# Convolution, layer norm, masked attention and top-4 routed mixture of experts

A Trainium2 kernel in raw Bass, and a series of changes to it. Each change is traced through the code, then its result is given.

The kernel runs a software pipeline over eight batches: step `s` does front work on batch `s + 2`, row maxima on batch `s + 1`, attention on batch `s` and routing on batch `s - 1`. Every engine runs the same list from `steps`, partly as literal steps and partly as a register loop, and semaphores with counts that grow with `s` order the engines. Normalised rows alternate between `n2s[0]` and `n2s[1]`, while `xT` and `row_i` are single buffers; the two `work` banks are shared according to `PLAN`. Routing computes row numbers on the Vector engine, then Pool scatters the rows by indirect DMA and Sync stores the rows for the shared expert. After the steps, the slots of expert rows are loaded, run through gated experts and scattered back, and the results are stored.

## The inputs

The reference program's inputs, by name, type and shape:

~~~text
x: float32 [8, 375, 128]
L0_tok_W: float32 [256, 640]
L0_tok_b: float32 [256]
L0_tok_gamma: float32 [256]
L0_tok_beta: float32 [256]
L0_tok_running_mean: float32 [256]
L0_tok_running_var: float32 [256]
L0_attn_attn_W: float32 [256, 768]
L0_attn_attn_b: float32 [768]
L0_attn_out_W: float32 [256, 256]
L0_attn_out_b: float32 [256]
L0_ffn_gate_w: float32 [16, 256]
L0_ffn_w1: float32 [16, 128, 256]
L0_ffn_w3: float32 [16, 128, 256]
L0_ffn_w2: float32 [16, 256, 128]
L0_ffn_sw1: float32 [128, 256]
L0_ffn_sw3: float32 [128, 256]
L0_ffn_sw2: float32 [256, 128]
~~~

## The kernel

This version passes the check below. Parts that the changes do not touch are left out, as marked.

~~~python
from contextlib import ExitStack
import numpy as np
import concourse.bass as bass
from concourse import mybir
B, T_IN, FEAT = 8, 375, 128
CONTEXT = 5
T = T_IN - (CONTEXT - 1)
D = 256
KC = D // 128
NT = -(-T // 128)
TP = NT * 128
ROWS = [min(128, T - 128 * t) for t in range(NT)]
H, HS = 16, 16
HH = H // 2
GROUPS = H // 4
PARTS = 3
Q_PART = [0, 0, 0, 1, 1, 2]
K_PART = [0, 1, 2, 0, 1, 0]
SROWS = HS * len(Q_PART)
XROWS = SROWS + PARTS
E, HID, TOPK = 16, 128, 4
N_WEIGHTS = 5
NE = E + 1
PICKS = TOPK + 1
C_EXPERT, C_WEIGHT, C_PLACE, C_OUTSIDE = D, D + PICKS, D + 2 * PICKS, D + 3 * PICKS
ROW = D + 3 * PICKS + 1
REGION = B * T + 128
MAX_TILES = (B * T * TOPK + E * 127) // 128
TILES_OF_ONE = -(-B * T // 128)
SLOTS = MAX_TILES + TILES_OF_ONE
DEEP = 8
OCTETS = -(-SLOTS // DEEP)
SHARED_OCTETS = TILES_OF_ONE // DEEP
EPS = 1e-5
NEG = -1.0e30
ROUTE_OPS = 13
VW = 32
# ... lines 38 to 41 left out
ALU = mybir.AluOpType
ACT = mybir.ActivationFunctionType
AX = mybir.AxisListType
WORK = ([("conv", 0, "F"), ("rt", 0, "R"), ("conv", 1, "F"), ("rt", 1, "R"), ("conv", 2, "F"), ("onorm", 0, "E"), ("lg", 0, "R")]
# ... lines 46 to 48 left out
PER_BATCH = {"conv": NT, "n1t": NT, "qk": 4, "v": NT, "onorm": GROUPS, "ot": KC, "mt": 2, "out": NT,
             "rt": KC, "lg": 1, "rk": 1}
AHEAD = {"F": 2, "M": 1, "E": 0, "R": -1}
def stages(s):
    return {"F": s + 2 < B, "M": 0 <= s + 1 < B, "E": 0 <= s < B, "R": 0 <= s - 1 < B}
# ... lines 54 to 64 left out
PLAN = work_plan()
# ... lines 66 to 68 left out
def build(nc, xT_d, convw_d, vec_d, qkb_d, wqkv_d, wo_d, gate_d, w13_d, w2_d, out_d):
    with ExitStack() as ctx:
        def sb(name, shape, dt=F32):
            return ctx.enter_context(nc.sbuf_tensor(name, shape, dt))
        def ps(name):
            return ctx.enter_context(nc.psum_tensor(name, [128, 2, 512], F32))
        def sem(name):
            return ctx.enter_context(nc.semaphore(name))
        qk_scratch = nc.dram_tensor("qk_scratch", (2, 2, PARTS, 128, T), BF16, kind="Internal").ap()
        expert_rows = nc.dram_tensor("expert_rows", (NE * REGION + 128, ROW), F32, kind="Internal").ap()
        results = nc.dram_tensor("results", (B * T * PICKS, D), F32, kind="Internal").ap()
# ... lines 80 to 95 left out
        V = [sb(f"V{p}", [128, NT, H, VW]) for p in range(2)]
# ... lines 97 to 140 left out
        def sbe(name, shape, dt=F32):
            return early.enter_context(nc.sbuf_tensor(name, shape, dt))
# ... lines 143 to 156 left out
        P = sbe("P", [128, 8, 2, T])
# ... lines 158 to 207 left out
        evac = {name: sem(f"{name}_evacuated") for name in PER_BATCH}
        def wait(eng, s, value):
            if not isinstance(value, int) or value > 0:
                eng.wait_ge(s, value)
        def wait_apart(eng, s, value):
            wait(eng, s, value)
            if not isinstance(value, int):
                eng.sem_inc(waited, 1)
        def plan(s, name, k):
            return PLAN[s if isinstance(s, int) else 1, name, k]
        def steps(eng, step):
            step(-2, 0, True, False, False, False)
            step(-1, 1, True, True, False, False)
            step(0, 0, True, True, True, False)
            step(1, 1, True, True, True, True)
            with eng.Fori(1, (B - 2) // 2) as pair:
                step(2 * pair, 0, True, True, True, True)
                step(2 * pair + 1, 1, True, True, True, True)
            step(B - 2, 0, False, True, True, True)
            step(B - 1, 1, False, False, True, True)
            step(B, 0, False, False, False, True)
        def octets(eng, octet):
            octet(0, DEEP, True, False)
            with eng.Fori(1, OCTETS - 1) as q:
                octet(q, DEEP, False, False)
            octet(OCTETS - 1, SLOTS - DEEP * (OCTETS - 1), False, True)
        block = ctx.enter_context(nc.Block())
        @block.sync
        def _(sp):
            sp.dma_start(vec[:].rearrange("p a d -> p (a d)"), vec_d.partition_broadcast(128)).then_inc(vec_in, 16)
            for dst, src in ((convw, convw_d), (wqkv, wqkv_d), (qkb, qkb_d), (wo, wo_d), (gate, gate_d)):
                sp.dma_start(dst[:], src).then_inc(const_in, 16)
            def step(s, p, F, M, X, R):
                f, m = s + 2, s + 1
                if F:
                    wait_apart(sp, conv_ready, NT * f)
                    sp.dma_start(xT[:], xT_d[bass.ds(f, 1)].rearrange("a p t -> (a p) t")).then_inc(x_in, 16)
                for half in range(2):
                    if M:
                        wait_apart(sp, evac["mt"], 2 * m + half + 1)
                        for i in range(PARTS):
                            sp.dma_start(Qs[1 - p][SROWS + i:SROWS + i + 1, half * HH:(half + 1) * HH, 0:T],
                                         nmT[i * HH:(i + 1) * HH, 0:T]).then_inc(nmax_in[half], 16)
                    if F:
                        wait_apart(sp, parts_ready, 4 * f + 2 * half + 2)
                        wait_apart(sp, stack_in[half], 16 * 12 * f)
                        sp.dma_start(qk_scratch[half].rearrange("q a p t -> p q a t"),
                                     qkp[:, :, :, half, :]).then_inc(qk_stored[half], 16)
                        if X:
                            wait_apart(sp, ex_ready, H * s + (half + 1) * HH)
                        wait_apart(sp, qk_stored[half], 16 * (f + 1))
                        for qk, (stack, part) in enumerate(((Qs, Q_PART), (Ks, K_PART))):
                            for c in range(len(part)):
                                sp.dma_start(stack[p][HS * c:HS * (c + 1), half * HH:(half + 1) * HH, 0:T],
                                             qk_scratch[half, qk, part[c]].rearrange("(h d) t -> d h t", d=HS)
                                             ).then_inc(stack_in[half], 16)
                if X and not M:
                    sp.wait_ge(v_mm_ready, NT * B)
                    sp.wait_ge(parts_ready, 4 * B)
                    sp.wait_ge(resid_ready, NT * B)
                    for half in range(2):
                        sp.wait_ge(qk_stored[half], 16 * B)
                    sp.wait_ge(n2_ready, NT * (B - 1))
                    for c in range(KC):
                        sp.dma_start(w13[:, c], w13_d[:, c]).then_inc(w_in, 16)
                    sp.wait_ge(ex_ready, H * (B - 1))
                    sp.dma_start(w2[:], w2_d).then_inc(w_in, 16)
                if R:
                    wait_apart(sp, position_ready, s)
                    for t in range(NT):
                        sp.dma_start(expert_rows[bass.ds(T * (s - 1) + 128 * t, ROWS[t])], n2s[1 - p][0:ROWS[t], t, :]
                                     ).then_inc(shared_sent, 16)
            sp.wait_ge(pad_const, 5)
            for row in (B * T, NE * REGION):
                sp.dma_start(expert_rows[row:row + 128], padding[:]).then_inc(pad_sent, 16)
            steps(sp, step)
            slot_regs = [sp.alloc_register(f"row{u}") for u in range(DEEP)]
            region_regs = [sp.alloc_register(f"region{e}") for e in range(E)]
            sp.wait_ge(shared_sent, 16 * NT * B)
            sp.wait_ge(pad_sent, 16 * 2)
            sp.wait_ge(pv_ready, GROUPS * B)
            sp.wait_ge(masked, H * B)
            def load_slot(q, u, row, first):
                j = DEEP * q + u
                if not first:
                    wait_apart(sp, rowt_ready, j - DEEP + 1)
                    wait_apart(sp, place_ready, j - DEEP + 1)
                sp.dma_start(rows[:, u, :], expert_rows[bass.ds(row, 128)]).then_inc(rows_in[u], 16)
            def octet(q, n):
                sp.load(slot_regs[0:n], slot_row_i[0:1, bass.ds(DEEP * q, n)])
                for u in range(n):
                    load_slot(q, u, sp.snap(slot_regs[u], min_val=0, max_val=NE * REGION), False)
# ... lines 300 to 303 left out
            for e in range(E):
                row = sp.snap(region_regs[e], min_val=0, max_val=NE * REGION)
                sp.dma_start(expert_rows[bass.ds(row, 128)], padding[:]).then_inc(pad_sent, 16)
            for q in range(1, SHARED_OCTETS):
                for u in range(DEEP):
# ... lines 309 to 317 left out
            def load(b, t):
                sp.dma_start(yc[0:ROWS[t], t, :], results[bass.ds(PICKS * (T * b + 128 * t), PICKS * ROWS[t])]
                             .rearrange("(p k) d -> p (k d)", k=PICKS)).then_inc(yc_in[t], 16)
            def store(b, t):
                wait_apart(sp, total_ready, NT * b + t + 1)
                sp.dma_start(out_d[bass.ds(T * b + 128 * t, ROWS[t])], total[0:ROWS[t], t, :]).then_inc(out_sent[t], 16)
# ... lines 324 to 334 left out
        def _(pe):
# ... lines 336 to 342 left out
                def bank(name, k):
                    b, was = plan(s, name, k)
                    if was is not None:
                        wait(pe, evac[was[0]], PER_BATCH[was[0]] * (s + was[2]) + was[1] + 1)
                    return work[:, b, :]
# ... lines 348 to 382 left out
                def transpose_raw(g):
                    w = bank("onorm", g)
                    pe.wait_ge(raw_ready, GROUPS * s + g + 1)
                    for t in range(NT):
                        mm = pe.transpose(w[:, 128 * t:128 * (t + 1)], oT_raw[:, g % 2, 128 * t:128 * (t + 1)], ident[:])
                    mm.then_inc(rawt_ready, 1)
# ... lines 389 to 396 left out
                def transpose_n1(t):
                    w = bank("n1t", t)
                    pe.wait_ge(n1_ready, NT * f + t + 1)
                    for c in range(KC):
                        mm = pe.transpose(w[:, 128 * c:128 * c + ROWS[t]], n1[0:ROWS[t], t, 128 * c:128 * (c + 1)],
                                          ident[0:ROWS[t], 0:ROWS[t]])
                    mm.then_inc(n1t_ready, 1)
# ... lines 404 to 412 left out
                def project_v(t):
                    w = bank("v", t)
                    for c in range(KC):
                        mm = pe.matmul(w[0:ROWS[t], 0:D], n1T[:, c, 128 * t:128 * t + ROWS[t]], wqkv[:, c, 2, :],
                                       start=(c == 0), stop=(c == KC - 1))
                    mm.then_inc(v_mm_ready, 1)
                def transpose_maxima(half):
                    w = bank("mt", half)
                    pe.wait_ge(nm_chain, 8 * m + 4 * half + 4)
                    for t in range(NT):
                        mm = pe.transpose(w.bitcast(BF16)[0:PARTS * HH, 128 * t:128 * (t + 1)],
                                          nm_parts[:, t, :, :].rearrange("p a h -> p (a h)"), ident_bf[:])
                    mm.then_inc(nmt_ready, 1)
                def transpose_o(c):
                    w = bank("ot", c)
                    if c == 0:
                        pe.wait_ge(evac["onorm"], GROUPS * (s + 1))
                    for t in range(NT):
                        mm = pe.transpose(w[:, 128 * t:128 * (t + 1)], o[:, t, 128 * c:128 * (c + 1)], ident[:])
                    mm.then_inc(ott_ready, 1)
# ... lines 433 to 440 left out
                def transpose_n2(c):
                    w = bank("rt", c)
                    pe.wait_ge(n2_ready, NT * s)
                    for t in range(NT):
                        mm = pe.transpose(w[:, 128 * t:128 * t + ROWS[t]], n2s[1 - p][0:ROWS[t], t, 128 * c:128 * (c + 1)],
                                          ident[0:ROWS[t], 0:ROWS[t]])
                    mm.then_inc(n2t_ready, 1)
# ... lines 448 to 512 left out
            steps(pe, step)
            pe.wait_ge(evac["rk"], B)
            pe.wait_ge(mxb_done, H * B)
            pe.transpose(mx[0:NE, 0, 0:128], next_row[:], ident[:]).then_inc(rows_no_ready, 1)
# ... lines 517 to 526 left out
            def transpose_rows(q, u):
                j = DEEP * q + u
                pe.wait_ge(rows_in[u], 16 * (q + 1))
                wait(pe, rowT_copied, j - 1)
                for c in range(KC):
                    mm = pe.transpose(work[:, u % 2, 128 * c:128 * (c + 1)], rows[:, u, 128 * c:128 * (c + 1)], ident[:])
                mm.then_inc(rowt_ready, 1)
            def hidden_units(j, u, e):
                pe.wait_ge(rowT_copied, j + 1)
                wait(pe, hidden_ready, j - 1)
                for c in range(KC):
                    mm = pe.matmul(ex[:, u % 2, 0:2 * HID], rowsT[:, u % 2, 128 * c:128 * (c + 1)],
                                   w13[:, c, bass.ds(e, 1), :].rearrange("p a h -> p (a h)"), start=(c == 0), stop=(c == KC - 1))
                mm.then_inc(hid_ready, 1)
            def transpose_hidden(j, u):
                pe.wait_ge(hidden_ready, j + 1)
                wait(pe, hiddenT_copied, j - 1)
                pe.transpose(mx[:, u % 2, 0:128], hidden[:, u % 2, :], ident[:]).then_inc(hiddent_ready, 1)
            def expert_out(j, u, e):
                pe.wait_ge(hiddenT_copied, j + 1)
                wait(pe, y_scaled, j - 1)
                pe.matmul(pv[:, u % 2, 0:D], hiddenT[:, u % 2, :], w2[:, bass.ds(e, 1), :].rearrange("p a d -> p (a d)"),
                          start=True, stop=True).then_inc(y_ready, 1)
            def octet(q, n, first, last):
                pe.load(expert_regs, slot_expert_i[0:1, bass.ds(DEEP * q, DEEP + 2)])
                expert = [pe.snap(reg, min_val=0, max_val=NE - 1) for reg in expert_regs]
                for u in range(n):
                    j = DEEP * q + u
                    if not (last and u == n - 1):
                        transpose_rows(q + (u + 1) // DEEP, (u + 1) % DEEP)
                    hidden_units(j, u, expert[u + 2])
                    if not (first and u < 1):
                        transpose_hidden(j - 1, u - 1)
                    if not (first and u < 2):
                        expert_out(j - 2, u - 2, expert[u])
                if last:
                    transpose_hidden(SLOTS - 1, n - 1)
                    expert_out(SLOTS - 2, n - 2, expert[n])
                    expert_out(SLOTS - 1, n - 1, expert[n + 1])
            transpose_rows(0, 0)
            octets(pe, octet)
        @block.scalar
        def _(act):
            act.wait_ge(prep, 1)
            def step(s, p, F, M, X, R):
                f, m = s + 2, s + 1
                def bank(name, k):
                    return work[:, plan(s, name, k)[0], :]
                def exponentials(h):
                    act.wait_ge(ex_ready, H * s + h + 1)
                    if h >= 8:
                        act.wait_ge(pv_ready, GROUPS * s + h // 4 - 1)
                    nc.scalar.activation(P[:, h % 8, :, :], ex[:, :, 0:T], ACT.Exp).then_inc(exp_done, 1)
                def copy_raw(g):
                    act.wait_ge(pv_ready, GROUPS * s + g + 1)
                    nc.scalar.activation(oT_raw[:, g % 2, 0:T], pv[:, g % 2, 0:T], ACT.Copy).then_inc(raw_ready, 1)
                def copy_n1T(t):
                    act.wait_ge(n1t_ready, NT * f + t + 1)
                    w = bank("n1t", t).rearrange("p (c n) -> p c n", n=128)
                    nc.scalar.activation(n1T[:, :, 128 * t:128 * t + ROWS[t]], w[:, 0:KC, 0:ROWS[t]],
                                         ACT.Copy).then_inc(evac["n1t"], 1)
                def first_part(u):
                    half, qk = u // 2, u % 2
                    act.wait_ge(qk_ready, 4 * f + u + 1)
                    wait(act, qk_stored[half], 16 * f)
                    nc.scalar.activation(qkp[:, qk, 0, half, :], bank("qk", u)[:, 0:T], ACT.Identity,
                                         bias=qkb[:, qk, half:half + 1]).then_inc(p1_ready, 1)
                def second_part(u):
                    half, qk = u // 2, u % 2
                    act.wait_ge(evac["qk"], 4 * f + u + 1)
                    nc.scalar.activation(qkp[:, qk, 1, half, :], r1[:, u % 2, :], ACT.Copy).then_inc(p2_done, 1)
                def copy_maxima(half):
                    act.wait_ge(nmt_ready, 2 * m + half + 1)
                    wait(act, nmax_in[1 - half], 16 * PARTS * (m + half))
                    nc.scalar.activation(nmT[:, 0:T], bank("mt", half).bitcast(BF16)[0:PARTS * HH, 0:T],
                                         ACT.Copy).then_inc(evac["mt"], 1)
                def copy_oT(c):
                    act.wait_ge(ott_ready, KC * s + c + 1)
                    nc.scalar.activation(oT[:, c, :], bank("ot", c)[:, 0:TP], ACT.Copy).then_inc(evac["ot"], 1)
                def copy_n2T(c):
                    act.wait_ge(n2t_ready, KC * (s - 1) + c + 1)
                    nc.scalar.activation(n2T[:, c, 0:T], bank("rt", c)[:, 0:T], ACT.Copy).then_inc(evac["rt"], 1)
                def choice_exponentials():
                    act.wait_ge(margin_ready, s)
                    nc.scalar.activation(e4[:], e4[:], ACT.Exp).then_inc(e4_ready, 1)
                for h in range(H):
                    if X:
                        exponentials(h)
                    if R and 2 <= h < 2 + KC:
                        copy_n2T(h - 2)
                    if R and h == 9:
                        choice_exponentials()
                    if F and 6 <= h < 9:
                        copy_n1T(h - 6)
                    if M and h == 9:
                        copy_maxima(0)
                    if F and h in (10, 11):
                        first_part(h - 10)
# ... lines 625 to 640 left out
            steps(act, step)
            act.wait_ge(table_ready, 2)
            def copy_rowsT(j, u):
                act.wait_ge(rowt_ready, j + 1)
                wait(act, hid_ready, j - 1)
                nc.scalar.activation(rowsT[:, u % 2, :], work[:, u % 2, 0:D], ACT.Copy).then_inc(rowT_copied, 1)
            def octet(q, n, first, last):
                for u in range(n):
                    j = DEEP * q + u
                    if not (last and u == n - 1):
                        copy_rowsT(j + 1, u + 1)
                    act.wait_ge(hid_ready, j + 1)
                    wait(act, hidden_ready, j - 1)
                    nc.scalar.activation(silu[:, u % 2, :], ex[:, u % 2, 0:HID], ACT.Silu).then_inc(silu_ready, 1)
            copy_rowsT(0, 0)
            octets(act, octet)
        @block.vector
        def _(dve):
# ... lines 659 to 669 left out
            nc.vector.tensor_scalar(wqkv[:, :, 0, :], wqkv[:, :, 0, :], HS ** -0.5, None, ALU.mult)
            nc.vector.tensor_scalar(qkb[:, 0, :], qkb[:, 0, :], HS ** -0.5, None, ALU.mult).then_inc(prep, 1)
            dve.wait_ge(pool_const, 8)
            dve.wait_ge(route_init, 15)
            nc.vector.tensor_copy(ident_bf[:], ident[:]).then_inc(dve_const, 1)
            nc.vector.tensor_tensor(bn_scale[:], gamma, bn_scale[:], ALU.mult).then_inc(dve_const, 1)
# ... lines 676 to 679 left out
            def step(s, p, F, M, X, R):
                f, m = s + 2, s + 1
                def bank(name, k):
                    return work[:, plan(s, name, k)[0], :]
                def maxima(h):
                    dve.wait_ge(mxa_ready, H * m + h + 1)
                    nc.vector.tensor_reduce(nmax[:, 2, h:h + 1], mx[:, 0, 0:T], AX.X, ALU.max, negate=True).then_inc(mxa_done, 1)
                    dve.wait_ge(mxb_ready, H * m + h + 1)
                    nc.vector.tensor_reduce(nmax[:, 0, h:h + 1], mx[:, 1, 0:128], AX.X, ALU.max, negate=True)
                    nc.vector.tensor_reduce(nmax[:, 1, h:h + 1], mx[:, 1, 128:384], AX.X, ALU.max, negate=True).then_inc(mxb_done, 1)
# ... lines 690 to 698 left out
                def ln1_stats(t):
# ... lines 700 to 704 left out
                    dve.wait_ge(ln_chain, 3 * n + 2)
                    nc.vector.tensor_scalar(mv[0:ROWS[t], t, 1:2], mv[0:ROWS[t], t, 1:2], EPS, None, ALU.add).then_inc(ln_chain, 1)
                def ln1_norm(t):
                    n = NT * f + t
                    dve.wait_ge(rstd_ready, n + 1)
                    nc.vector.tensor_scalar(n1[0:ROWS[t], t, :], hcur[0:ROWS[t], t, :], mv[0:ROWS[t], t, 0:1],
                                            rstd[0:ROWS[t], t:t + 1], ALU.subtract, ALU.mult).then_inc(n1_ready, 1)
                def residue(u):
                    half, qk = u // 2, u % 2
                    dve.wait_ge(p1_ready, 4 * f + u + 1)
                    wait(dve, parts_ready, 4 * f + u - 1)
                    nc.vector.scalar_tensor_tensor(out=r1[:, u % 2, :], in0=bank("qk", u)[:, 0:T], scalar=qkb[:, qk, half:half + 1],
                                                   in1=qkp[:, qk, 0, half, :], op0=ALU.add, op1=ALU.subtract
                                                   ).then_inc(evac["qk"], 1)
                def values(t):
                    dve.wait_ge(v_mm_ready, NT * f + t + 1)
                    if X and t == 0:
                        dve.wait_ge(pv_ready, GROUPS * (s + 1))
                    r = ROWS[t]
                    nc.vector.tensor_tensor(V[p][0:r, t, :, 0:HS], bank("v", t)[0:r, 0:D].rearrange("p (h d) -> p h d", h=H),
                                            v_b[0:r].rearrange("p (h d) -> p h d", h=H), ALU.add).then_inc(evac["v"], 1)
                def split_maxima(half):
                    n = 8 * m + 4 * half
                    src = nmax[:, :, half * HH:(half + 1) * HH]
                    dve.wait_ge(mxa_done, H * m + (half + 1) * HH)
                    dve.wait_ge(mxb_done, H * m + (half + 1) * HH)
                    wait(dve, nmt_ready, 2 * m + half)
                    nc.vector.tensor_copy(nm_parts[:, :, 0, :], src).then_inc(nm_chain, 1)
                    dve.wait_ge(nm_chain, n + 1)
# ... lines 734 to 738 left out
                def normalise(g):
                    dve.wait_ge(rawt_ready, GROUPS * s + g + 1)
                    if g:
                        dve.wait_ge(evac["onorm"], GROUPS * s + g)
                    w = bank("onorm", g)[:, 0:TP].rearrange("p (t j e) -> p t j e", t=NT, j=4)
                    nc.vector.reciprocal(rden[:], w[:, :, :, HS]).then_inc(rden_ready, 1)
                    dve.wait_ge(rden_ready, GROUPS * s + g + 1)
                    for t in range(NT):
                        last = nc.vector.tensor_tensor(
                            o[:, t, 64 * g:64 * (g + 1)].rearrange("p (j d) -> p j d", j=4), w[:, t, :, 0:HS],
                            rden[:, t, :].unsqueeze(2).to_broadcast([128, 4, HS]), ALU.mult)
                    last.then_inc(evac["onorm"], 1)
                def residual(t):
                    r, n = ROWS[t], NT * s + t
                    row = resid[0:r, bass.ds(n, 1), :].rearrange("p a d -> p (a d)")
                    dve.wait_ge(out_ready, n + 1)
                    nc.vector.tensor_tensor(row, bank("out", t)[0:r, 0:D], row, ALU.add).then_inc(evac["out"], 1)
                    wait_apart(dve, evac["out"], n + 1)
                    nc.vector.bn_stats(stats2[0:r, t, :], row).then_inc(ln2_chain, 1)
                    wait_apart(dve, ln2_chain, 3 * n + 1)
                    nc.vector.bn_aggr(mv2[0:r, t, :], stats2[0:r, t, :]).then_inc(ln2_chain, 1)
                    dve.wait_ge(ln2_chain, 3 * n + 2)
                    nc.vector.tensor_scalar(mv2[0:r, t, 1:2], mv2[0:r, t, 1:2], EPS, None, ALU.add).then_inc(ln2_chain, 1)
                def ln2_norm(t):
                    r, n = ROWS[t], NT * s + t
                    dve.wait_ge(rstd2_ready, n + 1)
                    nc.vector.tensor_scalar(n2s[p][0:r, t, 0:D], resid[0:r, bass.ds(n, 1), :].rearrange("p a d -> p (a d)"),
                                            mv2[0:r, t, 0:1], rstd2[0:r, t:t + 1],
                                            ALU.subtract, ALU.mult).then_inc(n2_ready, 1)
                def after(k):
                    dve.wait_ge(rt_chain, ROUTE_OPS * (s - 1) + k)
                def route_logits():
                    nc.vector.tensor_scalar(n2s[1 - p][:, :, C_PLACE:C_PLACE + PICKS], n2s[1 - p][:, :, C_PLACE:C_PLACE + PICKS], float(2 * PICKS * T), None,
                                            ALU.add).then_inc(rt_chain, 1)
                    dve.wait_ge(logits_ready, s)
                    nc.vector.tensor_copy(logit[:].rearrange("p t e -> p (t e)"), bank("lg", 0)[:, 0:NT * E]).then_inc(evac["lg"], 1)
                def route_top():
                    wait_apart(dve, evac["lg"], s)
                    for t in range(NT):
                        last = nc.vector.max(top8[:, t, :], logit[:, t, :])
                    last.then_inc(rt_chain, 1)
                def route_index():
                    wait_apart(dve, rt_chain, ROUTE_OPS * (s - 1) + 2)
                    for t in range(NT):
                        last = nc.vector.max_index(idx8[:, t, :], top8[:, t, :], logit[:, t, :])
                    last.then_inc(rt_chain, 1)
                    nc.vector.tensor_tensor(e4[:], top8[:, :, 0:TOPK], top8[:, :, 0:1].to_broadcast([128, NT, TOPK]),
                                            ALU.subtract).then_inc(margin_ready, 1)
                def route_onehot():
                    after(3)
                    nc.vector.tensor_copy(idxf[:], idx8[:, :, 0:TOPK]).then_inc(rt_chain, 1)
                    nc.vector.tensor_copy(n2s[1 - p][:, :, C_EXPERT:C_EXPERT + TOPK], idx8[:, :, 0:TOPK]).then_inc(rt_chain, 1)
                    after(5)
                    nc.vector.tensor_tensor(onehot[:], iota_e[:].unsqueeze(1).to_broadcast([128, NT * TOPK, E]),
                                            idxf[:].rearrange("p t k -> p (t k)").unsqueeze(2).to_broadcast([128, NT * TOPK, E]),
                                            ALU.is_equal).then_inc(rt_chain, 1)
                def route_chosen():
                    after(6)
                    nc.vector.tensor_reduce(position[:], onehot[:].rearrange("p (t k) e -> p t e k", k=TOPK),
                                            AX.X, ALU.add).then_inc(rt_chain, 1)
                    after(7)
                    nc.vector.tensor_copy(chosen[:], position[:]).then_inc(chosen_ready, 1)
# ... lines 801 to 808 left out
                def route_positions():
                    w = bank("rk", 0)
                    dve.wait_ge(ranks_ready, s)
                    dve.wait_ge(chosen_ready, s)
                    nc.vector.tensor_tensor(position[:], w[:, 0:NT * E].rearrange("p (t e) -> p t e", t=NT),
                                            next_row[:, 1:NE].unsqueeze(1).to_broadcast([128, NT, E]), ALU.add).then_inc(rt_chain, 1)
                    after(11)
                    nc.vector.tensor_tensor(next_row[:, 1:NE], next_row[:, 1:NE], w[:, NT * E:(NT + 1) * E],
                                            ALU.add).then_inc(evac["rk"], 1)
                    nc.vector.tensor_tensor(picked[:].rearrange("p (t k) e -> p t k e", k=TOPK),
                                            onehot[:].rearrange("p (t k) e -> p t k e", k=TOPK),
                                            position[:].unsqueeze(2).to_broadcast([128, NT, TOPK, E]), ALU.mult).then_inc(rt_chain, 1)
                    after(12)
                    nc.vector.tensor_reduce(row_f[:], picked[:], AX.X, ALU.add).then_inc(rt_chain, 1)
                    after(13)
                    wait(dve, rows_sent, 16 * NT * TOPK * (s - 1))
                    wait(dve, shared_sent, 16 * NT * (s - 1))
                    nc.vector.tensor_copy(row_i[:], row_f[:]).then_inc(position_ready, 1)
                ROUTE = {6: route_logits, 7: route_top, 8: route_index, 9: route_onehot, 10: route_chosen, 11: route_weights,
                         13: route_positions}
                for h in range(H):
                    if M:
                        maxima(h)
                    if R and h in ROUTE:
                        ROUTE[h]()
                    if F and 2 <= h < 5:
                        conv_evac(h - 2)
                    if F and 3 <= h < 6:
                        ln1_stats(h - 3)
# ... lines 838 to 872 left out
            dve.wait_ge(tb_chain, 1)
            nc.vector.tensor_scalar(needs[:], tile_start[:], count[:, 0:1], None, ALU.is_lt).then_inc(tb_chain, 1)
            dve.wait_ge(tb_chain, 2)
            nc.vector.tensor_reduce(tiles[:], needs[:], AX.X, ALU.add).then_inc(tb_chain, 1)
# ... lines 877 to 880 left out
            dve.wait_ge(tb_chain, 5)
            nc.vector.tensor_scalar(past[:], slot_no[:], last_slot[:, 0:1], None, ALU.is_ge).then_inc(tb_chain, 1)
            nc.vector.memset(slot_expert_i[:, 0:2], 0.0)
            nc.vector.memset(slot_expert_i[:, SLOTS + 2:], 0.0)
            dve.wait_ge(slots_ready, 1)
            nc.vector.tensor_scalar(slot_expert_i[:, 2:SLOTS + 2], pv[0:1, 0, 0:SLOTS], float(NE - 1), None, ALU.min).then_inc(table_ready, 1)
            nc.vector.tensor_scalar(slot_pick[:], pv[:, 0, 0:SLOTS], -1.0, None, ALU.add).then_inc(tb_chain, 1)
            nc.vector.tensor_tensor(slot_row[:], pv[0:1, 1, 0:SLOTS], slot_offset[:], ALU.add).then_inc(tb_chain, 1)
            dve.wait_ge(tb_chain, 8)
            nc.vector.tensor_scalar(slot_row_i[:], slot_row[:], float(NE * REGION), None, ALU.min).then_inc(table_ready, 1)
            def copy_hiddenT(j, u):
                dve.wait_ge(hiddent_ready, j + 1)
                wait(dve, y_ready, j - 1)
                nc.vector.tensor_copy(hiddenT[:, u % 2, :], mx[:, u % 2, 0:128]).then_inc(hiddenT_copied, 1)
            def gated(j, u):
                dve.wait_ge(silu_ready, j + 1)
                wait(dve, hiddent_ready, j - 1)
                nc.vector.tensor_tensor(hidden[:, u % 2, :], silu[:, u % 2, :], ex[:, u % 2, HID:2 * HID],
                                        ALU.mult).then_inc(hidden_ready, 1)
# ... lines 900 to 914 left out
            def scale(j, u):
                dve.wait_ge(y_ready, j + 1)
                nc.vector.tensor_scalar(scaled[:, u % DEEP, :], pv[:, u % 2, 0:D], factor[:, u % DEEP, 0:1], None, ALU.mult).then_inc(y_scaled, 1)
            def octet(q, n, first, last):
                for u in range(n):
                    j = DEEP * q + u
                    if not (first and u < 1):
                        copy_hiddenT(j - 1, u - 1)
                    gated(j, u)
                    if not (first and u < 2):
                        scale(j - 2, u - 2)
                    if not (last and u == n - 1):
                        places(q + (u + 1) // DEEP, (u + 1) % DEEP, first and u + 1 < DEEP)
                if last:
                    copy_hiddenT(SLOTS - 1, n - 1)
                    scale(SLOTS - 2, n - 2)
                    scale(SLOTS - 1, n - 1)
# ... lines 932 to 948 left out
        def _(pool):
            nc.gpsimd.memset(ident[:], 0.0).then_inc(pool_const, 1)
            nc.gpsimd.memset(mask_bf[:], 0.0).then_inc(pool_const, 1)
            pool.wait_ge(pool_const, 2)
            nc.gpsimd.affine_select(out=ident[:], in_=ident[:], pattern=[[-1, 128]], compare_op=ALU.not_equal, fill=1.0,
                                    base=0, channel_multiplier=1).then_inc(pool_const, 1)
# ... lines 955 to 959 left out
            nc.gpsimd.memset(ones_bf[:], 1.0).then_inc(route_const, 1)
            pool.wait_ge(route_const, 1)
            nc.gpsimd.affine_select(out=tri_bf[:], in_=tri_bf[:], pattern=[[1, 128]], compare_op=ALU.is_gt,
                                    fill=0.0, base=0, channel_multiplier=-1).then_inc(route_const, 1)
            nc.gpsimd.memset(padding[:], 0.0).then_inc(pad_const, 1)
            pool.wait_ge(pad_const, 1)
            nc.gpsimd.memset(padding[:, C_EXPERT:C_EXPERT + PICKS], -2.0).then_inc(pad_const, 1)
            nc.gpsimd.memset(padding[:, C_OUTSIDE:C_OUTSIDE + 1], float(B * T * PICKS)).then_inc(pad_const, 1)
            nc.gpsimd.memset(n2s[0][:], 0.0).then_inc(pad_const, 1)
            nc.gpsimd.memset(n2s[1][:], 0.0).then_inc(pad_const, 1)
            pool.wait_ge(pad_const, 5)
            for p, n2 in enumerate(n2s):
                nc.gpsimd.memset(n2[:, :, C_EXPERT + TOPK:C_EXPERT + PICKS], -1.0).then_inc(route_init, 1)
                nc.gpsimd.memset(n2[:, :, C_WEIGHT + TOPK:C_WEIGHT + PICKS], 1.0).then_inc(route_init, 1)
                nc.gpsimd.iota(n2[:, :, C_PLACE:C_PLACE + PICKS], pattern=[[PICKS * 128, NT], [1, PICKS]], base=PICKS * T * (p - 2),
                               channel_multiplier=PICKS, allow_small_or_imprecise_dtypes=True).then_inc(route_init, 1)
            for dst, pattern, per_partition in (
                    (slot_no[:], [[1, SLOTS]], 0), (slot_offset[:], [[128, SLOTS]], 0), (tile_start[:], [[128, TILES_OF_ONE]], 0),
                    (region_start[:], [[0, 1]], REGION), (next_row[:], [[REGION, NE]], 0), (up_to[:], [[1, NE]], -1)):
                nc.gpsimd.iota(dst, pattern=pattern, base=0, channel_multiplier=per_partition,
                               allow_small_or_imprecise_dtypes=True).then_inc(route_init, 1)
            nc.gpsimd.memset(ones_f[:], 1.0).then_inc(route_init, 1)
            pool.wait_ge(route_init, 13)
            nc.gpsimd.tensor_scalar(up_to[:], up_to[:], 0.0, None, ALU.is_ge).then_inc(route_init, 1)
            nc.gpsimd.memset(next_row[:, 0:1], float(B * T)).then_inc(route_init, 1)
            pool.wait_ge(vec_in, 16)
            nc.gpsimd.memset(neg_half[:], -0.5).then_inc(pool_const, 1)
            nc.gpsimd.tensor_scalar(bn_shift[:], var, EPS, None, ALU.add).then_inc(pool_const, 1)
            pool.wait_ge(pool_const, 7)
            nc.gpsimd.tensor_tensor(bn_scale[:], bn_shift[:], neg_half[:], ALU.pow).then_inc(pool_const, 1)
            pool.wait_ge(dve_const, 6)
            def step(s, p, F, M, X, R):
                f = s + 2
                def mask(h):
                    wait_apart(pool, exp_done, H * s + h + 1)
                    blocks = P[:, h % 8, :, 0:128]
                    nc.gpsimd.affine_select(out=blocks, in_=blocks, pattern=[[0, 2], [1, 128]], compare_op=ALU.is_ge,
                                            fill=0.0, base=0, channel_multiplier=-1)
                    block = P[:, h % 8, 1, T - 128:T]
                    nc.gpsimd.affine_select(out=block, in_=block, pattern=[[1, 128]], compare_op=ALU.is_ge,
                                            fill=0.0, base=0, channel_multiplier=-1).then_inc(masked, 1)
                def shift(t):
                    r, n = ROWS[t], NT * f + t
                    pool.wait_ge(bn_ready, n + 1)
                    nc.gpsimd.tensor_tensor(hcur[0:r, t, :], u2[0:r, t % 2, :], bn_shift[0:r], ALU.add).then_inc(h_ready, 1)
                    pool.wait_ge(h_ready, n + 1)
                    nc.gpsimd.tensor_tensor(resid[0:r, bass.ds(n, 1), :].rearrange("p a d -> p (a d)"), hcur[0:r, t, :],
                                            out_b[0:r], ALU.add).then_inc(resid_ready, 1)
                def inverse_deviation(t, chain, moments, out, n, ready):
                    pool.wait_ge(chain, 3 * n + 3)
                    nc.gpsimd.tensor_tensor(out[0:ROWS[t], t:t + 1], moments[0:ROWS[t], t, 1:2], neg_half[0:ROWS[t], 0:1],
                                            ALU.pow).then_inc(ready, 1)
                def parts(u):
                    half, qk, n = u // 2, u % 2, 4 * f + u
                    pool.wait_ge(p2_done, n + 1)
                    nc.gpsimd.tensor_tensor(qkp[:, qk, 2, half, :], r1[:, u % 2, :], qkp[:, qk, 1, half, :],
                                            ALU.subtract).then_inc(parts_ready, 1)
                for h in range(H):
                    if X:
                        mask(h)
                    if F and 2 <= h < 5:
                        shift(h - 2)
                    if F and 3 <= h < 6:
                        inverse_deviation(h - 3, ln_chain, mv, rstd, NT * f + h - 3, rstd_ready)
                    if F and h in (11, 12):
                        parts(h - 11)
                if F:
                    parts(2)
                    parts(3)
                def send(t):
                    for k in range(TOPK):
                        n = TOPK * t + k
                        nc.gpsimd.indirect_dma_start(
                            out=expert_rows, out_offset=bass.IndirectOffsetOnAxis(ap=row_i[0:ROWS[t], n:n + 1], axis=0),
                            in_=n2s[1 - p][0:ROWS[t], t, :], in_offset=None).then_inc(rows_sent, 16)
                if R:
                    wait_apart(pool, position_ready, s)
                    send(0)
                if X:
                    for t in range(NT):
                        inverse_deviation(t, ln2_chain, mv2, rstd2, NT * s + t, rstd2_ready)
                if R:
                    send(1)
                    send(2)
            steps(pool, step)
            def octet(q, n, first, last):
                for u in range(n):
                    wait_apart(pool, y_scaled, DEEP * q + u + 1)
                    nc.gpsimd.indirect_dma_start(
                        out=results, out_offset=bass.IndirectOffsetOnAxis(ap=place_i[:, u:u + 1], axis=0),
                        in_=scaled[:, u, :], in_offset=None, bounds_check=B * T * PICKS - 1, oob_is_err=False
                    ).then_inc(result_sent[u], 16)
            octets(pool, octet)
            def shared(b, t, first):
                r, n = ROWS[t], NT * b + t
                pool.wait_ge(yc_in[t], 16 * (b + 1))
                if not first:
                    pool.wait_ge(out_sent[t], 16 * b)
                nc.gpsimd.tensor_tensor(total[0:r, t, :], yc[0:r, t, TOPK * D:PICKS * D],
                                        resid[0:r, bass.ds(n, 1), :].rearrange("p a d -> p (a d)"), ALU.add).then_inc(shared_ready, 1)
            for t in range(NT):
                shared(0, t, True)
# ... lines 1062 to 1064 left out
def kernel(x, L0_tok_W, L0_tok_b, L0_tok_gamma, L0_tok_beta, L0_tok_running_mean, L0_tok_running_var,
# ... lines 1066 to 1088 left out
    args = [nc.dram_tensor(n, a.shape, F32, kind="ExternalInput").ap() for n, a in arrays.items()]
    out = nc.dram_tensor("out", (B * T, D), F32, kind="ExternalOutput").ap()
# ... lines 1091 to 1094 left out
~~~

## The check

Each version is built for the chip and then run in the instruction-level simulator with its race detector on. The run must end, and the outputs must be finite and agree with the reference within bounds. A version can fail by a data race (a PSUM bank conflict among them), a semaphore race, a deadlock, NaN or inf, wrong values, a read of memory that it has not written, or a refusal by the build. The simulator fills memory that was never written with NaN and refuses most reads of bytes that still belong to an earlier tile.

## Change 1, to the kernel above

~~~diff
--- before.py
+++ after.py
@@ -762,6 +762,9 @@
                 def ln2_norm(t):
                     r, n = ROWS[t], NT * s + t
                     dve.wait_ge(rstd2_ready, n + 1)
+                    if t == 0:
+                        wait(dve, rows_sent, 16 * NT * TOPK * (s - 1))
+                        wait(dve, shared_sent, 16 * NT * (s - 1))
                     nc.vector.tensor_scalar(n2s[p][0:r, t, 0:D], resid[0:r, bass.ds(n, 1), :].rearrange("p a d -> p (a d)"),
                                             mv2[0:r, t, 0:1], rstd2[0:r, t:t + 1],
                                             ALU.subtract, ALU.mult).then_inc(n2_ready, 1)
~~~

Before its first tile, `ln2_norm` now makes the Vector engine wait until `rows_sent` and `shared_sent` reach their counts for `s - 1` batches. Two things are to be checked: whether those counts cover every DMA that still reads `n2s[p]` when it is rewritten, and whether the Pool and Sync engines can bring both semaphores to those counts without needing anything the Vector engine issues after the wait.

Step `s` writes batch `s` into `n2s[p]`, where batch `s - 2` stood. The DMA readers of batch `s - 2` are issued in step `s - 1`: three Sync DMAs, 3 × 16 = 48 on `shared_sent`, and 12 indirect DMAs on Pool, 192 on `rows_sent`. Batches 0 to `s - 2` are `s - 1` batches, so the totals are 48(s − 1) and 192(s − 1), the awaited counts. For `s` of 0 and 1 the value is not positive and `wait` emits nothing.

`ln2_norm` first needs `rstd2_ready`. From step 1 on, Pool gives it for step `s` only behind `wait_apart(pool, position_ready, s)`, and that increment comes from `route_positions` of the same step. So Vector has already passed the same two waits, at the same counts, ahead of `position_ready`.

The new waits therefore find both counts reached and need nothing that Vector issues later. The transfers of batch `s - 1` start only after `position_ready`, behind the earlier waits, so they could not stand in for missing increments there.

Verdict: it passes the check.

Result: the version passed the check.

## Change 2, to the kernel above

~~~diff
--- before.py
+++ after.py
@@ -239,9 +239,6 @@
                 sp.dma_start(dst[:], src).then_inc(const_in, 16)
             def step(s, p, F, M, X, R):
                 f, m = s + 2, s + 1
-                if F:
-                    wait_apart(sp, conv_ready, NT * f)
-                    sp.dma_start(xT[:], xT_d[bass.ds(f, 1)].rearrange("a p t -> (a p) t")).then_inc(x_in, 16)
                 for half in range(2):
                     if M:
                         wait_apart(sp, evac["mt"], 2 * m + half + 1)
@@ -609,6 +606,9 @@
                 def choice_exponentials():
                     act.wait_ge(margin_ready, s)
                     nc.scalar.activation(e4[:], e4[:], ACT.Exp).then_inc(e4_ready, 1)
+                if F:
+                    wait_apart(act, conv_ready, NT * f)
+                    act.dma_start(xT[:], xT_d[bass.ds(f, 1)].rearrange("a p t -> (a p) t")).then_inc(x_in, 16)
                 for h in range(H):
                     if X:
                         exponentials(h)
~~~

The load of `xT` and its wait on `conv_ready` move from the Sync engine's step to the start of the Scalar engine's step. Two things are to be checked: whether the Scalar engine always reaches the load without waiting on work that itself needs `x_in`, and whether `xT` is rewritten only after every convolution of the previous batch has read it.

The load for batch `f = s + 2` now opens the Scalar engine's step. Ahead of the first load is only `act.wait_ge(prep, 1)`, which counts the Vector engine's scaling of `wqkv` and `qkb`, weights that Sync still loads under `const_in`. Ahead of each later load stand Scalar's instructions up to step `s - 1`, whose newest batch is `f - 1`. That batch's load was issued at the opening of step `s - 1`, so no wait in front of load `f` needs load `f`.

`xT` is one buffer. `wait_apart(act, conv_ready, NT * f)` stands directly before the DMA, and with three increments per batch the count 3f means that the convolutions of batches 0 to `f - 1` are through. `WORK` puts those convolutions early in the Tensor engine's step `s - 1`, and any bank they need back from Scalar is evacuated in step `s - 1` or earlier, ahead in Scalar's queue.

For `f` = 0 the count is 0 and nothing has read `xT`. Each batch still gets one DMA and 16 on `x_in`.

Verdict: it passes the check.

Result: the version passed the check.

## Change 3, to the kernel above

~~~diff
--- before.py
+++ after.py
@@ -567,7 +567,6 @@
             octets(pe, octet)
         @block.scalar
         def _(act):
-            act.wait_ge(prep, 1)
             def step(s, p, F, M, X, R):
                 f, m = s + 2, s + 1
                 def bank(name, k):
~~~

The Scalar engine's wait on `prep` ahead of its first step is removed. Two things are to be checked: whether `first_part` reads `qkb` only after its load and the Vector engine's scaling, by way of `qk_ready`, and whether every other Scalar instruction has its inputs ordered by its own waits rather than by `prep`.

In step -2 only `F` is true, so Scalar's first work is `copy_n1T(0)` at `h` = 6, behind `act.wait_ge(n1t_ready, NT * f + t + 1)`. That increment comes from `transpose_n1`, which waits for `n1_ready`, and `n1_ready` comes from `ln1_norm` in the Vector engine's steps. On Vector's in-order queue the scaling with `.then_inc(prep, 1)` stands earlier, with other instructions and waits between.

`first_part` follows at `h` = 10 and also waits for `qk_ready`, so the scaled `qkb` is behind it. One DMA loads all of `qkb`, and the in-place scaling already needed it, so the unscaled half `qkb[:, 1, :]` has arrived too.

The other functions of `step` carry their own waits: `ex_ready` for `exponentials`, `pv_ready` for `copy_raw`, `evac["qk"]` for `second_part`, `nmt_ready` for `copy_maxima`, `ott_ready` for `copy_oT`, `n2t_ready` for `copy_n2T`, `margin_ready` for `choice_exponentials`. Each names the producer of its input, and all stand behind that first `n1t_ready` in Scalar's queue. The removed wait ordered nothing that this chain does not.

Verdict: it passes the check.

Result: the version passed the check.

## Change 4, on top of change 1

~~~diff
--- before.py
+++ after.py
@@ -219,10 +219,10 @@
             step(-2, 0, True, False, False, False)
             step(-1, 1, True, True, False, False)
             step(0, 0, True, True, True, False)
-            step(1, 1, True, True, True, True)
-            with eng.Fori(1, (B - 2) // 2) as pair:
-                step(2 * pair, 0, True, True, True, True)
+            with eng.Fori(0, (B - 4) // 2) as pair:
                 step(2 * pair + 1, 1, True, True, True, True)
+                step(2 * pair + 2, 0, True, True, True, True)
+            step(B - 3, 1, True, True, True, True)
             step(B - 2, 0, False, True, True, True)
             step(B - 1, 1, False, False, True, True)
             step(B, 0, False, False, False, True)
~~~

The loop in `steps` now runs steps 1 to `B - 4` in odd-even pairs, and step `B - 3` is written out after it. Two things are to be checked: whether each step still runs once, in order, with its own buffer parity and flags, and whether bank assignments from `PLAN` and register-valued wait counts hold for step 1 inside the loop and step `B - 3` outside it.

With `B` = 8 the loop bound `(B - 4) // 2` is 2, so pairs 0 and 1 run steps 1, 2, 3 and 4, and literal steps 5, 6, 7 and 8 follow. `2 * pair + 1` has parity 1 and `2 * pair + 2` parity 0, and step 5 is written with 1. `stages(s)` gives four true values for `s` from 1 to 5, as passed. Every step runs once, in order, on its own buffer.

A register step reads `PLAN[1]`; for step 1 that is its own entry, directly after literal step 0. Step 5 now reads `PLAN[5]`, drawn from the same flags and the one `WORK` list: 13 `F`, 2 `M`, 9 `E` and 4 `R` items. The version it starts from already runs steps 2 to 5 on `PLAN[1]` and then joins a literal step to them, so the joint only moves from 5/6 to 4/5, between two full steps. All engines share `steps`, so producer and consumer look up the same bank.

At `s` = 1 the counts that are multiples of `s - 1` become register waits for 0, which pass, and the later ones grow as before.

Verdict: it passes the check.

Result: the version passed the check.

## Change 5, on top of change 4

~~~diff
--- before.py
+++ after.py
@@ -762,9 +762,6 @@
                 def ln2_norm(t):
                     r, n = ROWS[t], NT * s + t
                     dve.wait_ge(rstd2_ready, n + 1)
-                    if t == 0:
-                        wait(dve, rows_sent, 16 * NT * TOPK * (s - 1))
-                        wait(dve, shared_sent, 16 * NT * (s - 1))
                     nc.vector.tensor_scalar(n2s[p][0:r, t, 0:D], resid[0:r, bass.ds(n, 1), :].rearrange("p a d -> p (a d)"),
                                             mv2[0:r, t, 0:1], rstd2[0:r, t:t + 1],
                                             ALU.subtract, ALU.mult).then_inc(n2_ready, 1)
~~~

The waits on `rows_sent` and `shared_sent` are removed from `ln2_norm`, while those in `route_positions` and the rearranged loop stay. Two things are to be checked: whether `n2s[p]` is rewritten in each step only after the transfers of batch `s - 2` have read it, and whether the register-valued waits in `route_positions` carry the right counts from step 1, now inside the loop, onward.

In step `s` `ln2_norm` rewrites `n2s[p]`, read until then by batch `s - 2`: three Sync DMAs and 12 indirect DMAs issued in step `s - 1`. It first waits for `rstd2_ready`, which Pool produces only after `wait_apart(pool, position_ready, s)`. That increment is the `row_i` copy in `route_positions`, which stands behind Vector's waits for 192(s − 1) on `rows_sent` and 48(s − 1) on `shared_sent`. Those totals are batches 0 to `s - 2`, so the rewrite follows all these transfers. Steps 0 and 1 put the first batch into each buffer, and step 8 has no `X`.

In the loop `s` is `2 * pair + 1` or `2 * pair + 2` for pairs 0 and 1. The waits ask for 0 and 0 at step 1, 192 and 48 at step 2, 384 and 96 at step 3, 576 and 144 at step 4; literal step 5 asks for 768 and 192. Each full step adds 12 × 16 and 3 × 16. Batch `s - 1` cannot add early, because its sends on both engines await the `position_ready` increment that follows these waits. `row_i` is covered by the same line.

Verdict: it passes the check.

Result: the version passed the check.
